# A change to a kernel

A Trainium2 kernel in raw Bass. Each change is traced through the code before it is run; then its result is given, and at the end why.

## The inputs

From the reference program:

~~~python
kernel_name = 'mk_conv_attn_hybrid_d2_conv_nhwc128_8b78d5'
~~~

The reference program's inputs, by name, type and shape:

~~~text
x: float32 [4, 32, 128, 128]
L0_conv_key_w: float32 [1, 16, 16, 9, 2]
L0_conv_key_skip_w: float32 [1, 16]
L0_conv_key_skip_b: float32 [16]
L0_conv_query_w: float32 [1, 16, 16, 9, 2]
L0_conv_query_skip_w: float32 [1, 16]
L0_conv_query_skip_b: float32 [16]
L0_conv_value_w: float32 [1, 16, 16, 9, 2]
L0_conv_value_skip_w: float32 [1, 16]
L0_conv_value_skip_b: float32 [16]
L0_conv_proj_w: float32 [16, 1, 32, 17, 2]
L0_conv_proj_skip_w: float32 [16, 1]
L0_conv_proj_skip_b: float32 [1]
L0_conv_norm1_g: float32 [1]
L0_conv_norm1_b: float32 [1]
L0_conv_attn_norm_g: float32 [1]
L0_conv_attn_norm_b: float32 [1]
L0_conv_norm2_g: float32 [1]
L0_conv_norm2_b: float32 [1]
L0_conv_mixer_w1: float32 [1, 1, 32, 17, 2]
L0_conv_mixer_skip_w1: float32 [1, 1]
L0_conv_mixer_skip_b1: float32 [1]
L0_conv_mixer_norm_g1: float32 [1]
L0_conv_mixer_norm_b1: float32 [1]
L0_conv_mixer_w2: float32 [1, 1, 32, 17, 2]
L0_conv_mixer_skip_w2: float32 [1, 1]
L0_conv_mixer_skip_b2: float32 [1]
L0_conv_mixer_norm_g2: float32 [1]
L0_conv_mixer_norm_b2: float32 [1]
L0_conv_mixer_out_g: float32 [1]
L0_conv_mixer_out_b: float32 [1]
L1_attn_rotation_params: float32 [16384]
L1_attn_entangle_params: float32 [16384]
L1_attn_Wq: float32 [128, 128]
L1_attn_Wk: float32 [128, 128]
L1_attn_Wv: float32 [128, 128]
L1_ffn_router_w: float32 [128, 8]
L1_ffn_router_b: float32 [8]
L1_ffn_expert_w: float32 [8, 128, 128]
L1_ffn_expert_b: float32 [8, 128]
~~~

## The kernel

This version passes the check below. Parts that the changes do not touch are left out, as marked.

~~~python
from contextlib import ExitStack
import numpy as np
import concourse.bass as bass
from concourse import mybir
F32 = mybir.dt.float32
F32R = mybir.dt.float32r
F16 = mybir.dt.float16
ALU = mybir.AluOpType
ACT = mybir.ActivationFunctionType
AX = mybir.AxisListType
P = 128
NB, NT, NH, NW = 4, 32, 128, 128
# ... lines 13 to 29 left out
SEQ = NT * NH
KT = SEQ // P
QC = 512
NQC = SEQ // QC
# ... lines 34 to 84 left out
        self.before, self.per = self.n, per
# ... lines 86 to 96 left out
def semaphores(nc, held, stage, names):
    made = {n: nc.alloc_semaphore(f"{stage}_{n}") for n in names.split()}
    held.extend(made.values())
    return Names(made)
def memory(nc, ctx, where):
# ... lines 102 to 117 left out
    with ExitStack() as l0:
# ... lines 119 to 148 left out
        m.half = sb(l0, "half_inverse", [P, 2, GRP * NW])
# ... lines 150 to 171 left out
    with ExitStack() as l1:
        m.kH = sb(l1, "keys_high", [P, SEQ], F32R)
        m.kL = sb(l1, "keys_low", [P, SEQ], F32R)
        m.v = sb(l1, "values", [P, KT, 2 * D + 2], F16)
# ... lines 176 to 186 left out
        m.rden = sb(l1, "reciprocals", [P, 8])
        m.sums = sb(l1, "softmax_sums", [P, 4])
# ... lines 189 to 205 left out
def stage_tokens(nc, held, m, ins, tok, const):
    s = semaphores(nc, held, "tokens", "tables x weights cleared scalars v sums averaged added rooted stored ready")
# ... lines 208 to 210 left out
    with nc.Block() as block:
# ... lines 212 to 225 left out
        def _(act):
# ... lines 227 to 250 left out
            act.wait_ge(s.added, 1)
            act.activation(m.spare[:, 320:352], m.spare[:, 320:352], ACT.Sqrt).then_inc(s.rooted, 1)
            act.wait_ge(s.added, 2)
# ... lines 254 to 258 left out
        def _(pe):
            pe.wait_ge(s.tables, 32)
            pe.wait_ge(s.sums, 1)
            pe.matmul(m.ps[0][:, 0:32], m.batch, m.spare[:, 192:224], start=True, stop=True).then_inc(s.averaged, 1)
            pe.wait_ge(s.sums, 2)
            pe.matmul(m.ps[1][:, 0:32], m.batch, m.spare[:, 352:384], start=True, stop=True).then_inc(s.averaged, 1)
        @block.vector
        def _(vec):
# ... lines 267 to 272 left out
            with vec.Fori(0, 32) as g:
                c.enter(g, 1)
                c.step(vec.bn_stats(gs[:, g, :], m.a[:, :, bass.ds(g * 4, 4)]))
            c.leave(32)
            vec.tensor_tensor(two, gs[:, :, 1], gs[:, :, 4], ALU.add).then_inc(s.sums, 1)
# ... lines 278 to 284 left out
            vec.scalar_tensor_tensor(out=var, in0=var, scalar=1.0 / 512, in1=work, op0=ALU.mult, op1=ALU.add)\
                .then_inc(s.sums, 1)
            vec.wait_ge(s.averaged, 2)
            vec.tensor_scalar(rstd, m.ps[1][:, 0:32], EPS, None, ALU.add).then_inc(s.added, 1)
            vec.wait_ge(s.rooted, 1)
            c.step(vec.reciprocal(rstd, rstd))
            with vec.Fori(0, 32) as g:
                c.enter(g, 1)
                c.step(vec.tensor_scalar(m.a[:, :, bass.ds(g * 4, 4)], m.a[:, :, bass.ds(g * 4, 4)],
                                         mean[:, bass.ds(g, 1)], rstd[:, bass.ds(g, 1)], ALU.subtract, ALU.mult))
            c.leave(32)
            vec.drain().then_inc(s.ready, 1)
            with vec.Fori(0, 32) as g:
                c.enter(g, 1)
                c.step(vec.bn_stats(gs[:, g, :], m.a[:, bass.ds(g * 4, 4), :].rearrange("p a b -> p (a b)")))
            c.leave(32)
            c.step(vec.bn_aggr(m.col[:, 2:4], m.spare[:, 0:192]))
            vec.tensor_scalar(m.col[:, 3:4], m.col[:, 3:4], EPS, None, ALU.add).then_inc(s.added, 1)
            vec.wait_ge(s.rooted, 2)
            vec.wait_ge(s.scalars, 16 * (len(SCALARS) + 7))
            c.step(vec.reciprocal(m.col[:, 4:5], m.col[:, 4:5]))
# ... lines 306 to 312 left out
def stage_forward(nc, held, m, tok):
    s = semaphores(nc, held, "forward", "in0 in1 in2 in3 first copied second scaled v")
# ... lines 315 to 318 left out
    with nc.Block() as block:
        @block.sync
        def _(sp):
            def body(it):
                for u in range(UN):
                    g = it * UN + u
                    reached(sp, s.first, g - UN + 1)
                    sp.dma_start(m.load[:, u], tok_img[:, bass.ds(g * GRP, GRP), :]).then_inc(arrived[u], 16)
# ... lines 327 to 330 left out
        def _(pe):
# ... lines 332 to 344 left out
            for r in range(rounds):
                reached(pe, s.scaled, r - 3)
# ... lines 347 to 351 left out
        def _(act):
            with act.Fori(0, NG // UN) as it:
                for u in range(UN):
                    g = it * UN + u
                    act.wait_ge(s.first, g + 1)
                    act.copy(m.half33[:, bass.ds(g * GRP, GRP), :],
                             m.ps[u % 2][:, 0:GRP * FQ].rearrange("p (t x) -> p t x", t=GRP)).then_inc(s.copied, 1)
        @block.vector
        def _(vec):
            c = Chain(vec, s.v)
            for r in range(rounds):
                vec.wait_ge(s.second, r + 1)
                vec.tensor_scalar(m.ft[:, r * per:r * per + per, :].rearrange("p x y -> p (x y)"),
                                  m.ps[4 + r % 4][:, 0:per * FQ], m.col[:, 0:1], None, ALU.mult)\
                    .then_inc(s.scaled, 1)
            vec.wait_ge(s.scaled, rounds)
# ... lines 368 to 375 left out
    c.step(vec.scalar_tensor_tensor(out=im[:, 0:K17], in0=sc, scalar=-1.0, in1=cs, op0=ALU.mult, op1=ALU.subtract))
def stage_modes(nc, held, m):
# ... lines 378 to 388 left out
    with nc.Block() as block:
        @block.vector
        def _(vec):
# ... lines 392 to 431 left out
            for b in range(NB):
                q = slice(NT * b, NT * b + NT)
# ... lines 434 to 526 left out
def stage_scores(nc, held, m):
# ... lines 528 to 531 left out
    with nc.Block() as block:
        def operands(k, j):
            a, part = left[j]
            return over(m.modesT[:, k, part, :], 1, HEADS), over(a[:, k, :], 2, P)
        @block.vector
        def _(vec):
# ... lines 538 to 553 left out
            c.step(vec.reciprocal(w.r1, w.r1))
            c.step(vec.tensor_tensor(m.prob, m.expo, over(w.r1, 2, NT), ALU.mult))
            vec.wait_ge(s.cleared, 2)
            for b in range(NB):
                q = slice(NT * b, NT * b + NT)
# ... lines 559 to 562 left out
            for b in range(NB):
                q = slice(NT * b, NT * b + NT)
# ... lines 565 to 583 left out
        def _(act):
            for k in range(LOWT):
                if k:
                    act.wait_ge(s.used, 4 * (k - 1) + 4)
                a, part = left[3]
                for h in range(HEADS):
                    ins = act.activation(m.prod[:, 3, h, :], m.modesT[:, k, part, :], ACT.Copy, scale=a[:, k, h:h + 1])
# ... lines 591 to 598 left out
        def _(pe):
            for k in range(LOWT):
                for j in range(4):
                    pe.wait_ge(ready[j], k + 1)
                    for b in range(NB):
                        q = slice(NT * b, NT * b + NT)
# ... lines 605 to 607 left out
            for b in range(NB):
                q = slice(NT * b, NT * b + NT)
# ... lines 610 to 621 left out
def stage_mix(nc, held, m, mix):
    s = semaphores(nc, held, "mix", "v mixed added stored xm used summed free reduced dc turned copied coef")
# ... lines 624 to 627 left out
    with nc.Block() as block:
        @block.tensor
        def _(pe):
            def body(it):
                for u in range(4):
                    i = it * 4 + u
                    reached(pe, s.added, i - 3)
                    pe.matmul(m.ps[u][:, :], m.mixA, a[:, bass.ds(i * 512, 512)], start=True, stop=True)\
# ... lines 636 to 639 left out
            for i, (k, q) in enumerate(steps):
                m0, n = MT[k]
                if i < 2:
                    pe.wait_ge(s.added, NCH)
                reached(pe, s.used, i - 2)
                for part in (0, 1):
                    mm = pe.matmul(m.ps[2 * (i % 3) + part][0:n, :], m.modes[:, part, m0:m0 + n],
                                   m.probT[:, 4 * q:4 * q + 4, :], start=True, stop=True)
                mm.then_inc(s.xm, 1)
            for k, (m0, n) in enumerate(MT):
# ... lines 650 to 654 left out
                for part in (0, 1):
                    mm = pe.transpose(m.ps[k % 3][:, part * P:part * P + n], m.modesT[0:n, k, part, :], m.ident[0:n, 0:n])
# ... lines 657 to 666 left out
        def _(sp):
            sp.wait_ge(s.added, NCH)
# ... lines 669 to 672 left out
        def _(vec):
            c = Chain(vec, s.v)
            with vec.Fori(0, NCH // 4) as it:
                for u in range(4):
                    i = it * 4 + u
                    vec.wait_ge(s.mixed, i + 1)
                    vec.tensor_scalar(a[:, bass.ds(i * 512, 512)], m.ps[u][:, :], m.col[:, 9:10], None, ALU.add)\
                        .then_inc(s.added, 1)
            for i, (k, q) in enumerate(steps):
# ... lines 682 to 684 left out
                for j, (part, u) in enumerate([(0, w.ur), (1, w.ui), (0, w.ui), (1, w.ur)]):
                    src = m.ps[2 * (i % 3) + part][0:n, :].rearrange("p (h t) -> p h t", h=4)
                    ins = vec.tensor_tensor(m.zprod[0:n, i % 2, j], src, over(u[0:n, k, 4 * q:4 * q + 4], 2, P), ALU.mult)
                ins.then_inc(s.used, 1)
                if q == 3:
                    vec.wait_ge(s.summed, i + 1)
                    for part in (0, 1):
                        ins = vec.tensor_reduce(m.modesT[0:n, k, part, :], m.zsum[0:n, part].rearrange("p h t -> p t h"),
# ... lines 693 to 717 left out
    return vec.scalar_tensor_tensor(out=g[:, 0, :, 1], in0=ip, scalar=-1.0, in1=im_, op0=ALU.mult, op1=ALU.subtract)
# ... lines 719 to 742 left out
def group(images, g):
    return images[:, bass.ds(g * GRP, GRP), :]
def banked(m, bank):
    return m.ps[bank][:, :].rearrange("p (t w) -> p t w", t=GRP)
def stage_inverse(nc, held, m, kind, mix=None, ins=None):
# ... lines 748 to 751 left out
    with nc.Block() as block:
        @block.sync
        def _(sp):
            if kind == 'proj':
                mix_img = mix.rearrange("t h w -> h t w")
                def load(t, u):
                    reached(sp, s.used, t - UN + 1)
                    sp.dma_start(group(m.b, t), mix_img[:, bass.ds(t * GRP, GRP), :]).then_inc(arrived[u], 16)
# ... lines 760 to 764 left out
        def _(pool):
            pool.memset(m.stage[:, :, GRP * FM:], 0.0)
            def step(t, u):
                if live(t):
                    reached(pool, s.cols, t - 1)
                    pool.tensor_copy(m.stage[0:FM, u % 2, 0:GRP * FM].rearrange("p (t x) -> p t x", t=GRP),
                                     m.coefT[:, :, bass.ds(t * GRP, GRP)].rearrange("p x t -> p t x"))\
# ... lines 772 to 778 left out
        def _(pe):
            def step(t, u):
# ... lines 781 to 788 left out
                if live(g):
                    pe.wait_ge(s.colsc, g + 1)
                    reached(pe, s.pre if kind == 'mix1' else s.used, g - 1)
                    pe.matmul(m.ps[2 + (u - 1) % 2][:, :], m.rows, m.half[0:FM, (u - 1) % 2, :], start=True, stop=True)\
# ... lines 793 to 803 left out
        def _(act):
            def step(t, u):
                if live(t):
                    act.wait_ge(s.cols, t + 1)
                    reached(act, s.rows, t - 1)
                    act.copy(m.half[0:FM, u % 2, :], m.ps[u % 2][0:FM, :]).then_inc(s.colsc, 1)
# ... lines 810 to 816 left out
                if kind == 'mix1' and live(g):
                    act.wait_ge(s.first, g + 1)
                    act.copy(m.half17[:, bass.ds(g * GRP, GRP), :],
# ... lines 820 to 823 left out
        def _(vec):
            def step(t, u, it):
                if kind == 'mix1' and live(t):
                    reached(vec, s.ready, t - 1)
                    for j in range(GRP):
                        img = t * GRP + j
                        e = vec.tensor_scalar(m.tmp[:, u % 2, j, :], m.b[:, bass.ds(img, 1), :],
                                              m.aff[:, 4, bass.ds(img, 1)], m.aff[:, 5, bass.ds(img, 1)],
# ... lines 832 to 849 left out
                if kind != 'mix1' and live(g):
                    if isinstance(g, int) and g == NG - 1:
                        vec.wait_ge(s.used, NG)
                    for j in range(GRP):
                        img = g * GRP + j
                        vec.bn_stats(m.stat[:, bass.ds(img, 1), :], dest[:, bass.ds(img, 1), :])
# ... lines 856 to 862 left out
def stage_factors(nc, held, m, kind):
    s = semaphores(nc, held, "factors_" + kind, "v ones sums summed added rooted")
    half = m.spare[:, 128:2176]
    ones, total, mean, var = m.spare[:, 0:P], half[:, 0:128], half[:, 128:256], half[:, 256:384]
    root, root2, t = half[:, 384:512], half[:, 512:640], half[:, 640:768]
    dev = half[:, 768:1024].rearrange("p (t k) -> p t k", k=2)
# ... lines 869 to 871 left out
    with nc.Block() as block:
        @block.tensor
        def _(pe):
            pe.wait_ge(s.ones, 1)
            for i, src in enumerate([total, t]):
                pe.wait_ge(s.sums, i + 1)
                pe.matmul(m.ps[i][:, 0:P], ones, src, start=True, stop=True).then_inc(s.summed, 1)
        @block.scalar
        def _(act):
            for i, (dst, src) in enumerate([(root, var), (root2, t)][:2 if kind == 'proj' else 1]):
                act.wait_ge(s.added, i + 1)
                act.activation(dst, src if i else root, ACT.Sqrt).then_inc(s.rooted, 1)
        @block.vector
        def _(vec):
            c = Chain(vec, s.v)
            vec.memset(ones, 1.0).then_inc(s.ones, 1)
            vec.tensor_tensor(total, m.stat[:, :, 1], m.stat[:, :, 4], ALU.add).then_inc(s.sums, 1)
# ... lines 889 to 894 left out
            vec.scalar_tensor_tensor(out=t, in0=t, scalar=float(NW // 2), in1=var, op0=ALU.mult, op1=ALU.add)\
                .then_inc(s.sums, 1)
            vec.wait_ge(s.summed, 2)
            c.step(vec.tensor_scalar(var, m.ps[1][:, 0:P], 1.0 / PIX, None, ALU.mult))
            vec.tensor_scalar(root, var, EPS, None, ALU.add).then_inc(s.added, 1)
            vec.wait_ge(s.rooted, 1)
            g, b = (2, 3) if kind == 'proj' else (14, 15)
            c.step(vec.reciprocal(root, root))
# ... lines 903 to 905 left out
            if kind == 'proj':
                c.step(vec.tensor_tensor(t, sc1, sc1, ALU.mult))
                c.step(vec.tensor_tensor(t, t, var, ALU.mult))
                vec.tensor_scalar(t, t, EPS, None, ALU.add).then_inc(s.added, 1)
                vec.wait_ge(s.rooted, 2)
                c.step(vec.reciprocal(root2, root2))
# ... lines 912 to 916 left out
def stage_attended(nc, held, m):
    s = semaphores(nc, held, "attended", "normed staged first copied")
    with nc.Block() as block:
        @block.vector
        def _(vec):
            def step(t, u):
                if live(t):
                    for j in range(GRP):
                        img = bass.ds(t * GRP + j, 1)
# ... lines 926 to 929 left out
                if live(g):
                    vec.wait_ge(s.first, g + 1)
                    vec.tensor_copy(m.half17[:, bass.ds(g * GRP, GRP), :],
# ... lines 933 to 936 left out
        def _(act):
            def step(t, u):
                act.wait_ge(s.normed, t + 1)
                reached(act, s.first, t - 1)
                for j in range(GRP):
                    img = bass.ds(t * GRP + j, 1)
# ... lines 943 to 956 left out
def stage_mixer(nc, held, m, i):
    s = semaphores(nc, held, f"mixer{i}", "v second added rooted coef turned copied")
# ... lines 959 to 964 left out
    with nc.Block() as block:
# ... lines 966 to 974 left out
        def _(act):
            act.wait_ge(s.added, 1)
# ... lines 977 to 979 left out
        def _(vec):
# ... lines 981 to 999 left out
            vec.tensor_scalar(var, var, EPS, None, ALU.add).then_inc(s.added, 1)
            vec.wait_ge(s.rooted, 1)
            c.step(vec.reciprocal(root, root))
# ... lines 1003 to 1006 left out
def stage_residual(nc, held, m, ins):
# ... lines 1008 to 1011 left out
    with nc.Block() as block:
        @block.sync
        def _(sp):
            def body(it):
                for u in range(UN):
                    g = it * UN + u
                    reached(sp, s.whole, g - UN + 1)
                    sp.dma_start(load[:, u], x_img[:, bass.ds(g * GRP, GRP), :]).then_inc(arrived[u], 16)
# ... lines 1020 to 1023 left out
        def _(act):
            def step(t, u):
                for j in range(GRP):
                    img = bass.ds(t * GRP + j, 1)
# ... lines 1028 to 1041 left out
        def _(vec):
            def step(t, u):
# ... lines 1044 to 1049 left out
                if live(g):
                    if isinstance(g, int) and g == NG - 1:
                        vec.wait_ge(s.whole, NG)
                    for j in range(GRP):
                        img = bass.ds(g * GRP + j, 1)
                        vec.bn_stats(m.stat[:, img, :], m.b[:, img, :])
            sweep(vec, step, 1)
def row_factors(vec, c, st, fac, factor, rooted):
# ... lines 1058 to 1064 left out
    c.step(vec.scalar_tensor_tensor(out=dev, in0=q, scalar=1.0 / D, in1=dev, op0=ALU.mult, op1=ALU.add))
    vec.tensor_scalar(dev, dev, EPS, None, ALU.add).then_inc(factor, 1)
    vec.wait_ge(rooted, 1)
    c.step(vec.reciprocal(dev, dev))
def stage_normed(nc, held, m, ins):
    s = semaphores(nc, held, "normed", "v loaded turned mapsc maps done rooted factor staged turnedr copied scaled units")
# ... lines 1071 to 1076 left out
    with nc.Block() as block:
# ... lines 1078 to 1085 left out
        def _(pe):
            pe.wait_ge(s.loaded, 80)
            pe.wait_ge(s.scaled, 1)
# ... lines 1089 to 1112 left out
        def _(vec):
# ... lines 1114 to 1123 left out
            c.step(vec.reciprocal(unit[:, 3:4], unit[:, 2:3]))
            vec.tensor_scalar(diag, m.ident, unit[:, 2:3], None, ALU.mult)
            vec.tensor_scalar(raw[:, 4, :], raw[:, 4, :], unit[:, 3:4], None, ALU.mult).then_inc(s.scaled, 1)
# ... lines 1127 to 1135 left out
            def step(t, u):
                reached(vec, s.turnedr, t - 1)
                for j in range(GRP):
                    img = t * GRP + j
                    e = vec.tensor_scalar(ln[:, u % 2, j, :], m.b[:, bass.ds(img, 1), :], fac[:, 0, bass.ds(img, 1)],
                                          fac[:, 1, bass.ds(img, 1)], ALU.subtract, ALU.mult)
# ... lines 1142 to 1144 left out
def stage_attention(nc, held, m):
    s = semaphores(nc, held, "attn", "proj_k proj_v k_high k_low k_squared k_norm k_norm_copied v_copied turned v_high "
                   "v_low proj_q q_high q_low q_squared q_norm q_norm_copied scores dist inner outer high low "
                   "summed_high summed_low left_a left_b sums merged scaled added")
    a = m.a[:, :, :].rearrange("p a b -> p (a b)")
    NC = SEQ // 512
    START = 2
    TILES = NQC * KT
    def results(c, slot):
        return a[:, bass.ds((c - slot) * QC, 2 * QC)].rearrange("p (j s d) -> p j s d", j=4, s=2)
    def both(j):
        return m.ps[4 + j][:, 0:2 * D + 2].rearrange("p (s d) -> p s d", s=2)[:, :, 0:D]
    with nc.Block() as block:
        @block.tensor
        def _(pe):
            for sem in (s.summed_high, s.summed_low):
                pe.sem_inc(sem, START)
            def project_queries(c):
                pe.wait_ge(s.q_norm_copied, START + c)
                pe.matmul(m.ps[3][:, :], m.maps[:, 0, :], a[:, bass.ds(c * QC, QC)], start=True, stop=True)\
                    .then_inc(s.proj_q, 1)
            def query_norms(c, slot):
                pe.wait_ge(s.q_squared, c + 1)
                pe.wait_ge(s.q_low, c + 1)
                pe.matmul(m.ps[3][:, :], m.halves[:, :], m.q2[:, slot, :], start=True, stop=True).then_inc(s.q_norm, 1)
            def norm_and_turn(b, ch):
                n = b * NC + ch
                pe.wait_ge(s.k_squared, n + 1)
                for j in range(4):
                    mm = pe.matmul(m.ps[6][:, ch * 4 + j:ch * 4 + j + 1], m.wt[:, ch % 2, j * P:j * P + P],
                                   m.halves[:, 0:1], start=True, stop=True)
                mm.then_inc(s.k_norm, 1)
                if ch >= 2:
                    pe.wait_ge(s.v_low, n - 1)
                pe.wait_ge(s.v_copied, n + 1)
                for j in range(4):
                    mm = pe.transpose(m.ps[7 if ch % 2 else 2][:, j * P:j * P + P], m.dist[:, ch % 2, j * P:j * P + P],
                                      m.ident)
                mm.then_inc(s.turned, 1)
            with pe.Fori(0, NB) as b:
                pe.wait_ge(s.dist, START + b * TILES)
                pe.wait_ge(s.left_a, START + b * (NQC * 2))
                pe.wait_ge(s.left_b, START + b * (NQC * 2))
                project_queries(b * NQC)
                for ch in range(NC):
                    n = b * NC + ch
                    src = a[:, bass.ds(n * 512, 512)]
                    if ch >= 2:
                        pe.wait_ge(s.k_low, n - 1)
                        pe.wait_ge(s.k_squared, n - 1)
                    pe.matmul(m.ps[ch % 2][:, :], m.maps[:, 1, :], src, start=True, stop=True).then_inc(s.proj_k, 1)
                    if ch >= 2:
                        pe.wait_ge(s.v_copied, n - 1)
                    pe.matmul(m.ps[4 + ch % 2][:, :], m.maps[:, 2, :], src, start=True, stop=True).then_inc(s.proj_v, 1)
                    if ch == 0:
                        query_norms(b * NQC, 0)
                    else:
                        norm_and_turn(b, ch - 1)
                norm_and_turn(b, NC - 1)
                for sem in (s.k_low, s.k_squared, s.v_low, s.v_copied):
                    pe.wait_ge(sem, (b + 1) * NC)
                pe.wait_ge(s.k_norm_copied, b + 1)
                def run(qc, slot, first, last):
                    c = b * NQC + qc
                    n0 = c * KT
                    def scores(k):
                        tile, q = k % KT, (slot + k // KT) % 2
                        if k == KT:
                            pe.wait_ge(s.q_low, c + 2)
                        if not first or k >= LEAD:
                            pe.wait_ge(s.dist, START + n0 + k + 1 - (2 if tile < 2 else 3))
                        for i, (key, query) in enumerate(((m.kH, m.qH), (m.kL, m.qH), (m.kH, m.qL))):
                            mm = pe.matmul(m.ps[tile % 3][:, :], key[:, tile * P:tile * P + P], query[:, q, :],
                                           start=(i == 0), stop=(i == 2))
                        mm.then_inc(s.scores, 1)
                    def sum_low(k):
                        pe.wait_ge(s.low, START + n0 + k + 1)
                        for j in range(4):
                            mm = pe.matmul(m.ps[4 + j][:, 0:D + 1], m.wL[:, k % 2, j * P:j * P + P],
                                           m.v[:, k, 0:D + 1], start=False, stop=(k == KT - 1))
                        mm.then_inc(s.summed_low, 1)
                    if first:
                        for k in range(LEAD):
                            scores(k)
# ... lines 1229 to 1237 stand in the diff
                            if k == 0 and not first:
                                pe.wait_ge(s.left_a if j < 2 else s.left_b, START + (c - 1) * 2 + j % 2 + 1)
                            mm = pe.matmul(m.ps[4 + j][:, 0:2 * D + 1], m.wH[:, k % 2, j * P:j * P + P],
                                           m.v[:, k, 0:2 * D + 1], start=(k == 0), stop=False)
                        mm.then_inc(s.summed_high, 1)
                        if k > 0:
                            sum_low(k - 1)
                    sum_low(KT - 1)
                run(0, 0, True, False)
                with pe.Fori(0, NQC // 2 - 1) as pair:
                    for i in (1, 2):
                        run(pair * 2 + i, i % 2, False, False)
                run(NQC - 1, 1, False, True)
        @block.vector
# ... lines 1252 to 1264 stand in the diff
                    if ch < NC:
                        vec.wait_ge(s.proj_k, n + 1)
                        vec.tensor_copy(m.kH[:, part], m.ps[ch % 2][:, :]).then_inc(s.k_high, 1)
                    if ch < NC:
                        vec.wait_ge(s.k_high, n + 1)
                        vec.tensor_tensor(m.kL[:, part], m.ps[ch % 2][:, :], m.kH[:, part], ALU.subtract)\
                            .then_inc(s.k_low, 1)
                    if ch > 0:
                        tiles = slice(4 * ch - 4, 4 * ch)
                        vec.wait_ge(s.v_high, n)
                        vec.tensor_tensor(m.v[:, tiles, D + 1:2 * D + 1],
                                          m.ps[2 if ch % 2 else 7][:, :].rearrange("p (j d) -> p j d", j=4),
                                          m.v[:, tiles, 0:D], ALU.subtract).then_inc(s.v_low, 1)
                vec.wait_ge(s.k_norm, (b + 1) * NC)
                vec.tensor_copy(m.k2[:, :], m.ps[6][:, 0:KT]).then_inc(s.k_norm_copied, 1)
                vec.wait_ge(s.k_norm_copied, b + 1)
                def distances(qc, slot, k):
                    c = b * NQC + qc + k // KT
                    t, slot = (b * NQC + qc) * KT + k, (slot + k // KT) % 2
                    if k % KT == 0:
                        vec.wait_ge(s.q_norm_copied, START + c + 1)
                    vec.wait_ge(s.scores, t + 1)
                    vec.wait_ge(s.outer, START + t - 1)
                    vec.scalar_tensor_tensor(out=m.dist[:, k % 2, :], in0=m.ps[k % KT % 3][:, :],
                                             scalar=m.k2[:, k % KT:k % KT + 1], in1=m.q2[:, slot, :],
                                             op0=ALU.subtract, op1=ALU.subtract).then_inc(s.dist, 1)
                def high_part(qc, k):
                    t = (b * NQC + qc) * KT + k
                    vec.wait_ge(s.outer, START + t + 1)
                    vec.wait_ge(s.summed_high, START + t - 1)
                    vec.wait_ge(s.low, START + t - 1)
                    vec.tensor_copy(m.wH[:, k % 2, :], m.wt[:, k % 2, :]).then_inc(s.high, 1)
                def leave_banks(qc, slot):
# ... lines 1298 to 1332 stand in the diff
                            distances(qc, slot, k + 1)
                        high_part(qc, k)
# ... lines 1335 to 1356 stand in the diff
                act.sem_inc(sem, START)
            def square_queries(c, slot):
                act.wait_ge(s.proj_q, c + 1)
                act.wait_ge(s.q_low, c + 1)
                act.activation(m.q2[:, slot, :], m.ps[3][:, :], ACT.Square).then_inc(s.q_squared, 1)
            def copy_norms(c, slot):
                act.wait_ge(s.q_norm, c + 1)
                act.copy(m.q2[:, slot, :], m.ps[3][:, :]).then_inc(s.q_norm_copied, 1)
            with act.Fori(0, NB) as b:
                act.wait_ge(s.low, START + b * TILES)
                act.wait_ge(s.summed_high, START + b * TILES)
                act.wait_ge(s.summed_low, START + b * TILES)
                square_queries(b * NQC, 0)
                for ch in range(NC + 1):
                    n = b * NC + ch
                    if ch < NC:
                        act.wait_ge(s.proj_v, n + 1)
                        if ch >= 2:
                            act.wait_ge(s.turned, n - 1)
                        act.copy(m.dist[:, ch % 2, :], m.ps[4 + ch % 2][:, :]).then_inc(s.v_copied, 1)
                    if ch == 0:
                        copy_norms(b * NQC, 0)
                    if ch < NC:
                        act.wait_ge(s.k_low, n + 1)
                        if ch >= 2:
                            act.wait_ge(s.k_norm, n - 1)
                        act.activation(m.wt[:, ch % 2, :], m.ps[ch % 2][:, :], ACT.Square).then_inc(s.k_squared, 1)
                    if ch > 0:
                        act.wait_ge(s.turned, n)
                        act.copy(m.v[:, 4 * ch - 4:4 * ch, 0:D],
                                 m.ps[2 if ch % 2 else 7][:, :].rearrange("p (j d) -> p j d", j=4)).then_inc(s.v_high, 1)
                act.wait_ge(s.k_norm, (b + 1) * NC)
                def leave_banks(qc, slot):
# ... lines 1390 to 1396 stand in the diff
                def run(qc, slot, first, last):
                    n0 = (b * NQC + qc) * KT
                    for k in range(KT):
                        act.wait_ge(s.dist, START + n0 + k + 1)
                        act.activation(m.dist[:, k % 2, :], m.dist[:, k % 2, :], ACT.Exp, scale=2.0).then_inc(s.inner, 1)
                        act.wait_ge(s.low, START + n0 + k - 1)
                        act.wait_ge(s.inner, n0 + k + 1)
# ... lines 1404 to 1412 stand in the diff
                    for i in (1, 2):
                        run(pair * 2 + i, i % 2, False, False)
                run(NQC - 1, 1, False, True)
                leave_banks(NQC - 1, 1)
        @block.gpsimd
        def _(pool):
            pool.sem_inc(s.low, START)
            with pool.Fori(0, NB * NQC) as c:
                for k in range(KT):
                    pool.wait_ge(s.high, START + c * KT + k + 1)
                    pool.wait_ge(s.summed_low, START + c * KT + k - 1)
                    pool.tensor_tensor(m.wL[:, k % 2, :], m.wt[:, k % 2, :], m.wH[:, k % 2, :], ALU.subtract)\
                        .then_inc(s.low, 1)
def stage_experts(nc, held, m, ins, out):
    s = semaphores(nc, held, "experts", "loaded v factor rooted normed turned copied logits shifted exp gates gates_turned "
                   "gates_copied biased tiles scaled_a scaled_b scaled_sum reduced partly result stored0 stored1")
    out_img = out.rearrange("b t h w -> h (b t) w")
    ONE = 1
    stored = [s.stored0, s.stored1]
    with nc.Block() as block:
        @block.sync
        def _(sp):
            with nc.allow_non_contiguous_dma(reason="weights of the experts, once"):
                sp.dma_start(m.w8[:, :].rearrange("p (e c) -> p e c", e=EXPERTS),
                             ins['L1_ffn_expert_w'].rearrange("e d c -> d e c")).then_inc(s.loaded, 16)
                sp.dma_start(m.rw[:, :], ins['L1_ffn_router_w']).then_inc(s.loaded, 16)
                sp.dma_start(m.rb[:, :], ins['L1_ffn_router_b'].partition_broadcast(P)).then_inc(s.loaded, 16)
                sp.dma_start(m.eb[:, :], ins['L1_ffn_expert_b']).then_inc(s.loaded, 16)
            with sp.Fori(0, NG // 2) as it:
                for u in (0, 1):
                    g = it * 2 + u
                    sp.wait_ge(s.result, g + 1)
                    sp.dma_start(out_img[:, bass.ds(g * GRP, GRP), :], m.y[:, u]).then_inc(stored[u], 16)
            for u in (0, 1):
                sp.wait_ge(stored[u], NG // 2 * 16)
        @block.tensor
        def _(pe):
            pe.wait_ge(s.loaded, 64)
            def experts(g, u, tiles):
                for j in tiles:
                    n = g * GRP + j
                    reached(pe, s.scaled_a, n - 1)
                    reached(pe, s.scaled_b, n - 1)
                    for h in (0, 1):
                        mm = pe.matmul(m.ps[4 + 2 * (j % 2) + h][:, :], m.lnT[:, u, j, :], m.w8[:, 512 * h:512 * h + 512],
                                       start=True, stop=True)
                    mm.then_inc(s.tiles, 1)
            def step(t, u):
                if live(t):
                    pe.wait_ge(s.normed, t + 1)
                    reached(pe, s.copied, t)
                    for j in range(GRP):
                        mm = pe.transpose(m.ps[0][:, j * P:j * P + P], m.ln[:, u % 2, j, :], m.ident)
                    mm.then_inc(s.turned, 1)
                g, v = t - 1, (u - 1) % 2
                if live(g):
                    pe.wait_ge(s.gates_copied, g + 1)
                    reached(pe, s.result, g)
                    for j in range(GRP):
                        mm = pe.matmul(m.ps[3][:, j * D:j * D + D], m.gT[:, v, j, :], m.eb[:, :], start=True, stop=True)
                    mm.then_inc(s.biased, 1)
                    experts(g, v, (0, 1))
                if live(t):
                    pe.wait_ge(s.copied, t + 1)
                    reached(pe, s.shifted, t)
                    for j in range(GRP):
                        mm = pe.matmul(m.ps[1][:, j * EXPERTS:j * EXPERTS + EXPERTS], m.lnT[:, u % 2, j, :], m.rw[:, :],
                                       start=True, stop=True)
                    mm.then_inc(s.logits, 1)
                if live(g):
                    experts(g, v, (2, 3))
                if live(t):
                    pe.wait_ge(s.gates, t + 1)
                    reached(pe, s.gates_copied, t)
                    for j in range(GRP):
                        mm = pe.transpose(m.ps[2][0:EXPERTS, j * P:j * P + P], m.gt[:, u % 2, 5, j, :], m.ident)
                    mm.then_inc(s.gates_turned, 1)
            sweep(pe, step, 1)
        @block.scalar
        def _(act):
# ... lines 1493 to 1531 left out
        def _(vec):
# ... lines 1533 to 1536 left out
            def normed(t, u):
                reached(vec, s.turned, t - 1)
                for j in range(GRP):
                    img = bass.ds(t * GRP + j, 1)
# ... lines 1541 to 1558 left out
            def gates(t, u):
# ... lines 1560 to 1576 left out
                c.step(vec.reciprocal(total, total))
# ... lines 1578 to 1644 left out
def kernel(**inputs):
# ... lines 1646 to 1659 left out
    return got.results[0]["result"]
~~~

## The check

Each version is built for the chip and then run in the instruction-level simulator with its race detector on. The run must end, and the outputs must be finite and agree with the reference within bounds. A version can fail by a data race, a semaphore race, a deadlock, NaN or inf, wrong values, a read of memory that it has not written, or a refusal by the build. The simulator fills memory that was never written with NaN and refuses most reads of bytes that still belong to an earlier tile. The race detector takes semaphore waits and drains, with what follows from them, as order. Queue order serves between TensorE's matmuls and transposes, except in the row-tile case below; on another engine it does not order a compute instruction's write after an earlier compute instruction's read, whatever the distance. It also counts as data races, when nothing orders them, two engines on one PSUM bank and 32-partition quadrant, reads included; two matmuls from different row tiles of one tiling mode into one bank and quadrant; and two Pool instructions in which different Q7 cores both read or both write the same 16 partitions, the cores being counted from each operand's start partition. A wait on an engine's compute instruction covers its earlier compute instructions. Most reads of SBUF or PSUM bytes last written under another tensor's name are refused, padding included.

## Change 1, to the kernel above

~~~diff
--- before.py
+++ after.py
@@ -1229,9 +1229,9 @@
                     for k in range(KT):
                         if k + LEAD < (KT if last else KT + LEAD):
                             scores(k + LEAD)
-                        if k == 8 and not last:
+                        if k == 12 and not last:
                             project_queries(c + 1)
-                        if k == 17 and not last:
+                        if k == 22 and not last:
                             query_norms(c + 1, 1 - slot)
                         pe.wait_ge(s.high, START + n0 + k + 1)
                         for j in range(4):
@@ -1252,13 +1252,15 @@
         def _(vec):
             for sem in (s.q_norm_copied, s.dist, s.high, s.left_a, s.added):
                 vec.sem_inc(sem, START)
-            def split_queries(c, slot):
+            def high_queries(c, slot):
                 vec.wait_ge(s.proj_q, c + 1)
                 vec.tensor_copy(m.qH[:, slot, :], m.ps[3][:, :]).then_inc(s.q_high, 1)
+            def low_queries(c, slot):
                 vec.wait_ge(s.q_high, c + 1)
                 vec.tensor_tensor(m.qL[:, slot, :], m.ps[3][:, :], m.qH[:, slot, :], ALU.subtract).then_inc(s.q_low, 1)
             with vec.Fori(0, NB) as b:
-                split_queries(b * NQC, 0)
+                high_queries(b * NQC, 0)
+                low_queries(b * NQC, 0)
                 for ch in range(NC + 1):
                     n = b * NC + ch
                     part = slice(ch * 512, ch * 512 + 512)
@@ -1298,35 +1300,41 @@
                     c = b * NQC + qc
                     vec.wait_ge(s.summed_high, START + (c + 1) * KT)
                     vec.wait_ge(s.summed_low, START + (c + 1) * KT)
-                    vec.wait_ge(s.added, START + c)
+                    vec.wait_ge(s.added, START + c * 2)
                     for j in (0, 1):
                         vec.tensor_copy(m.sums[:, j:j + 1], m.ps[4 + j][:, D:D + 1])
                         vec.tensor_copy(results(c, slot)[:, j], both(j)).then_inc(s.left_a, 1)
-                def merge(qc, slot):
+                def merge(qc, slot, half):
                     c = b * NQC + qc
                     vec.wait_ge(s.left_a, START + (c + 1) * 2)
                     vec.wait_ge(s.left_b, START + (c + 1) * 2)
-                    vec.reciprocal(m.rden[:, 0:4], m.sums[:, :])
+                    part = slice(2 * half, 2 * half + 2)
+                    vec.reciprocal(m.rden[:, part], m.sums[:, part])
                     r = results(c, slot)
-                    vec.tensor_tensor(r[:, :, 0], r[:, :, 0], r[:, :, 1], ALU.add).then_inc(s.merged, 1)
-                def finish(qc, slot):
+                    vec.tensor_tensor(r[:, part, 0], r[:, part, 0], r[:, part, 1], ALU.add).then_inc(s.merged, 1)
+                def divide(qc, slot, half):
                     c = b * NQC + qc
                     r = results(c, slot)
-                    vec.wait_ge(s.merged, c + 1)
-                    for j in range(4):
+                    vec.wait_ge(s.merged, c * 2 + half + 1)
+                    for j in (2 * half, 2 * half + 1):
                         e = vec.scalar_tensor_tensor(out=r[:, j, 0], in0=r[:, j, 0], scalar=m.rden[:, j:j + 1],
                                                      in1=m.unit[:, :], op0=ALU.mult, op1=ALU.mult)
                     e.then_inc(s.scaled, 1)
-                    vec.wait_ge(s.scaled, c + 1)
-                    x = m.b[:, bass.ds(c * 4, 4), :]
-                    vec.tensor_tensor(x, r[:, :, 0], x, ALU.add).then_inc(s.added, 1)
-                def statistics(qc, slot):
+                def add(qc, slot, half):
                     c = b * NQC + qc
-                    vec.wait_ge(s.added, START + c + 1)
-                    vec.tensor_copy(m.rden[:, 4:8], m.rden[:, 0:4])
-                    for j in range(4):
+                    vec.wait_ge(s.scaled, c * 2 + half + 1)
+                    x = m.b[:, bass.ds(c * 4 + 2 * half, 2), :]
+                    vec.tensor_tensor(x, results(c, slot)[:, 2 * half:2 * half + 2, 0], x, ALU.add).then_inc(s.added, 1)
+                def statistics(qc, slot, half):
+                    c = b * NQC + qc
+                    vec.wait_ge(s.added, START + c * 2 + half + 1)
+                    part = 2 * half
+                    vec.tensor_copy(m.rden[:, 4 + part:6 + part], m.rden[:, part:part + 2])
+                    for j in (2 * half, 2 * half + 1):
                         row = bass.ds(c * 4 + j, 1)
                         vec.bn_stats(m.st[:, row, :], m.b[:, row, :])
+                LATER = {2: (merge, 0), 3: (merge, 1), 5: (divide, 0), 6: (divide, 1), 8: (add, 0), 10: (add, 1),
+                         12: (statistics, 0), 14: (statistics, 1)}
                 def run(qc, slot, first, last):
                     for k in range(KT):
                         if k + 1 < KT or not last:
@@ -1335,22 +1343,22 @@
                         if not first:
                             if k == 0:
                                 leave_banks(qc - 1, 1 - slot)
-                            if k == 2:
-                                merge(qc - 1, 1 - slot)
-                            if k == 4:
-                                finish(qc - 1, 1 - slot)
-                            if k == 7:
-                                statistics(qc - 1, 1 - slot)
-                        if k == 12 and not last:
-                            split_queries(b * NQC + qc + 1, 1 - slot)
+                            if k in LATER:
+                                part, half = LATER[k]
+                                part(qc - 1, 1 - slot, half)
+                        if k == 16 and not last:
+                            high_queries(b * NQC + qc + 1, 1 - slot)
+                        if k == 18 and not last:
+                            low_queries(b * NQC + qc + 1, 1 - slot)
                 distances(0, 0, 0)
                 run(0, 0, True, False)
                 with vec.Fori(0, NQC // 2 - 1) as pair:
                     for i in (1, 2):
                         run(pair * 2 + i, i % 2, False, False)
                 run(NQC - 1, 1, False, True)
-                for part in (leave_banks, merge, finish, statistics):
-                    part(NQC - 1, 1)
+                leave_banks(NQC - 1, 1)
+                for part, half in LATER.values():
+                    part(NQC - 1, 1, half)
         @block.scalar
         def _(act):
             for sem in (s.outer, s.left_b):
@@ -1390,7 +1398,7 @@
                     c = b * NQC + qc
                     act.wait_ge(s.summed_high, START + (c + 1) * KT)
                     act.wait_ge(s.summed_low, START + (c + 1) * KT)
-                    act.wait_ge(s.added, START + c)
+                    act.wait_ge(s.added, START + c * 2)
                     for j in (2, 3):
                         act.copy(m.sums[:, j:j + 1], m.ps[4 + j][:, D:D + 1])
                         act.copy(results(c, slot)[:, j], both(j)).then_inc(s.left_b, 1)
@@ -1404,9 +1412,9 @@
                         act.activation(m.wt[:, k % 2, :], m.dist[:, k % 2, :], ACT.Exp).then_inc(s.outer, 1)
                         if k == 0 and not first:
                             leave_banks(qc - 1, 1 - slot)
-                        if k == 12 and not last:
+                        if k == 20 and not last:
                             square_queries(b * NQC + qc + 1, 1 - slot)
-                        if k == 20 and not last:
+                        if k == 25 and not last:
                             copy_norms(b * NQC + qc + 1, 1 - slot)
                 run(0, 0, True, False)
                 with act.Fori(0, NQC // 2 - 1) as pair:
~~~

### Trace

1. The diff, hunk by hunk.
- PE: `project_queries(c + 1)` moves from k 8 to 12, `query_norms` from 17 to 22 (bank 3; `proj_q`, `q_norm`).
- Vector: `split_queries` becomes `high_queries` and `low_queries` (`m.qH`, `m.qL`, bank 3; `q_high`, `q_low`).
- Vector: `leave_banks` waits `START + c * 2` on `added`; merge, divide, add and statistics work by halves (`m.sums`, `m.rden`, results in `m.a`, `m.b`, `m.st`; `merged`, `scaled`, `added` rise twice per chunk).
- Vector run: dispatch through `LATER`, high at k=16, low at k=18; the tail walks `LATER.values()`.
- ACT: the `added` wait is doubled; `square_queries` moves from 12 to 20, `copy_norms` from 20 to 25.

2. Constants: SEQ = 32·128 = 4096, KT = 32, NQC = 8, QC = 512. From `"p (j s d) -> p j s d", j=4, s=2` over 1024 elements, D = 128. The value of LEAD is not printed. Scores rotate over `m.ps[tile % 3]`, so bank 3 is used here only by the query chain.

3. Is bank 3 still handed over cleanly? For chunk c+1, PE waits `q_norm_copied` at START+c+1, so ACT's copy for chunk c is finished before the new matmul. Vector reads after `proj_q` c+2 at k=16 and again at k=18. ACT squares only after `q_low` reaches c+2, so Vector's two reads are over. PE's norm matmul waits `q_squared` and `q_low`, both c+2. ACT copies after `q_norm` c+2. Each pair of engines is separated by a wait; the Trainium skill's PSUM page makes bank × quadrant the unit, and no two engines hold bank 3 together.

4. Can the later positions form a cycle? At PE k=12 the projection needs only an old copy (ACT k=25 of the previous chunk, or the start-up copy). Vector at k=16 has passed `high_part(16)`, whose wait `summed_high >= START + t - 1` means PE finished k=14, so `proj_q` exists. ACT at k=20 waits for Vector's k=18, which needs outer 18 and scores 19, both issued earlier by ACT and PE. PE at k=22 has waited for high 21, hence outer 21, and ACT issues outer 21 after squaring at k=20; so `q_squared` comes. ACT at k=25 needs PE's k=22 matmul, issued before PE waits for high 22. Before it stands `scores(22 + LEAD)`, which waits for a `dist` two or three tiles back: for LEAD 2 or 3 that is about tile 21 to 23, and Vector's `distances` for those tiles do not depend on ACT's copy. No cycle.

5. Are the queries ready for the next chunk? `scores(k)` at k = 32 waits `q_low` c+2, from Vector k=18. `distances(.., 32)` at Vector k=31 waits `q_norm_copied` START+(c+1)+1, from ACT k=25. Both precede their users for any small LEAD. If LEAD were so large that PE reached scores(32) before k=12, the old positions would matter too; but the three score banks and the waits `k >= LEAD` put it near three.

6. Does writing the other slot overrun readers? `m.qH[:, 1-slot]` and `m.qL` were last read by PE scores of chunk c-1; Vector has waited `scores` for tiles of chunk c, and a wait on an engine's compute instruction covers its earlier compute instructions. `m.q2[:, 1-slot]` was last read by Vector's distances of chunk c-1, and ACT at k=20 has waited `dist` n0+21. Closed.

7. Does the later projection read overwritten `m.a`? It reads chunk c+1. During run c, the post-processing touches results(c-1): chunks c-1 and c when c has slot 1, chunks c-2 and c-1 when c has slot 0. Chunk c+1 is in neither. It is overwritten only by `leave_banks` of c (slot 0) or later, which waits `summed_high` of all of chunk c, after PE's k=12 matmul. Closed.

8. Semaphore values by hand. Chunk 0, processed in run 1: merge(0) gives merged 1, merge(1) gives 2; divide waits 1 and 2 through `c * 2 + half + 1`; scaled goes to 1 and 2; add waits 1 and 2; added goes START+1, START+2; statistics waits exactly those. Chunk 5: merged 11 and 12, waits 11 and 12. Chunk 31, in the tail: 63 and 64, added START+63 and START+64. `leave_banks` of chunk 1 waits START+2, both halves of chunk 0; chunk 8 in batch 1 waits START+16, provided by the tail of batch 0. All readers of `added` in the printed lines (Vector twice, ACT once) were rescaled.

9. Could wait 2c+1 be met by the other half's increment? All increments of `merged` come from Vector, which is strict FIFO by the Trainium skill's tensor-engine page; merge(0) stands before merge(1). The `added` START is a Vector increment too. No second engine increments them.

10. Data hazards of the halves. merge(half) waits both `left_a` and `left_b` at START+(c+1)·2, so sums columns and results for all j are written, the `m.sums` copies preceding the incremented copies. The reciprocal for a half precedes the incremented add of that half, so divide's wait covers `m.rden[:, j]`. Divide's e covers both j. add reads only its two scaled tiles and `m.b` rows 4c+2h, 4c+2h+1; statistics reads the same rows after `added`.

11. Write after read of `m.rden` and `m.sums`. statistics(1) of chunk c-1 copies rden at k=14 of run c. The next merge waits `left_a` for chunk c, whose `leave_banks` waited `summed_high` for all of chunk c; PE reached that after `high` of k=31, a Vector instruction later than the copy. So the order is established by semaphores. In the tail, statistics of the batch's last chunk likewise precede Vector increments that the next batch's merge depends on. `m.sums` is rewritten only after `added` START+2c on both engines, which lies after both reciprocals. Columns 4:8 have no printed reader inside the stage.

12. Results region shared by slots 0 and 1: both `leave_banks` wait for both halves of the previous chunk added, the last read of that region. In-place ops use identical in and out patterns. `r[:, part, 0]` is [P,2,128], matching `r[:, part, 1]`; x is [P,2,128]. Vector operands are SBUF and start at partition 0, so no quadrant trouble.

13. Python scope: `part` and `half` in `run` are locals; `merge` and `statistics` set their own `part`. The tail loop rebinds the outer `part` only after its key-slice use. Dictionary order in the tail is merge, divide, add, statistics, as the waits need.

14. Weighing: no fault found. The riskiest new access is `leave_banks` overwriting the shared result region, closed by `wait_ge(s.added, START + c * 2)` on Vector and ACT; next is ACT's later bank 3 read, closed by `q_low`. The forecast is that it passes.

Verdict before the run: it passes the check (chance of passing: 92 in 100).

### Result

The version passed the check.

## Why change 1 passed

A near version failed with a data race:

~~~text
RaceCondition: Single-core race (core 0)
WRITE(reciprocals) without proper synchronization with prior op WRITE(reciprocals) which is DVE instruction #2095, but this WRITE is only synchronized with DVE instructions through #2094.
Prior Instruction I-10487 : DVE TensorCopy wait:S[attn_added]>=R[DVE_tmp_10484] out=[dt.float32@reciprocals_set+4:[[8, 128], [1, 4]]] in=[dt.float32@reciprocals_set:[[8, 128], [1, 4]]] 
Current Instruction I-10513 : DVE TensorCopy wait:S[attn_added]>=R[DVE_tmp_10510] out=[dt.float32@reciprocals_set+4:[[8, 128], [1, 4]]] in=[dt.float32@reciprocals_set:[[8, 128], [1, 4]]] 
~~~

From that version to this one:

~~~diff
--- before.py
+++ after.py
@@ -1329,5 +1329,6 @@
                     c = b * NQC + qc
                     vec.wait_ge(s.added, START + c * 2 + half + 1)
-                    vec.tensor_copy(m.rden[:, 4:8], m.rden[:, 0:4])
+                    part = 2 * half
+                    vec.tensor_copy(m.rden[:, 4 + part:6 + part], m.rden[:, part:part + 2])
                     for j in (2 * half, 2 * half + 1):
                         row = bass.ds(c * 4 + j, 1)
~~~

Each half of `statistics` now copies its own columns. `part = 2 * half` with `m.rden[:, 4 + part:6 + part]` writes columns 4:6, then 6:8, so the two copies share no bytes.

The near version copied `m.rden[:, 4:8]` in both halves. Its message names those two TensorCopy instructions, each writing four columns at `reciprocals_set+4`. The later copy waits only on `added`, which `add` for half 1 raises before the half-0 copy. Hence synchronization reaches #2094 while the earlier copy is #2095.

The adjacent numbers make the batch tail the likely place: `LATER.values()` puts (add, 1) directly before (statistics, 0), and nothing after the half-0 copy is awaited. Inside `run`, the copies at k=12 and k=14 are separated by `high_part`'s `outer` wait at k=14, which depends on `distances(14)`, issued at Vector k=13, after the first copy.

The deciding rule comes from the message: the checker does not accept queue order between two Vector writes to the same bytes. The Trainium skill calls Vector's queue strict FIFO; chip harm is not run. The kernel before the change copied 4:8 once per chunk, with many awaited Vector instructions between.

The trace in hindsight. The forecast was right. Steps 8 to 11 carried it, following the doubled semaphores and the halved buffers. Step 11 treated writes after reads of `m.rden` and ended "Columns 4:8 have no printed reader inside the stage"; that is true but leaves the two copies' write against write unexamined, the exact fault of the near version, and step 14 ranked another place as riskiest. Step 4's "about tile 21 to 23" is too wide: for LEAD 2 or 3, k is 24 or 25 and the wait `k + 1 - 3` reaches tiles 21 or 22, not 23; the no-cycle finding stands. Step 12's "Vector operands are SBUF" is false as a general statement: it holds for merge, divide, add and statistics, while `leave_banks`, `high_queries` and `low_queries` read `m.ps`; no fault follows from it. Steps 4 and 5 guess at LEAD, which is left out; the pass settles that doubt for the simulator only.

To carry over. When one Vector step is split into halves, check that each half's plain copy writes only its own columns, since a wait on an earlier increment does not cover the other half's copy, least of all in a tail without intervening waits.
